# A change to a kernel

A Trainium2 kernel in raw Bass. Each change is traced through the code before it is run; then its result is given, and at the end why.

## The inputs

From the reference program:

~~~python
kernel_name = 'mk_recurrent_d2_jaxref_r8_dc5f8d'
~~~

The reference program's inputs, by name, type and shape:

~~~text
L0_attn_x: float32 [2, 1024, 128]
L0_attn_WQ: float32 [128, 128]
L0_attn_WK: float32 [128, 128]
L0_attn_WV: float32 [128, 128]
L0_attn_WO: float32 [128, 128]
L0_ffn_gate: float32 [128, 8]
L0_ffn_experts_w1: float32 [8, 128, 512]
L0_ffn_experts_w2: float32 [8, 512, 128]
L0_ffn_experts_w3: float32 [8, 128, 512]
L1_attn_W_omega: float32 [128, 128]
L1_attn_b_omega: float32 [128]
L1_attn_log_scale: float32 [128]
L1_attn_ln_gamma: float32 [512]
L1_attn_ln_beta: float32 [512]
L1_attn_W1: float32 [256, 512]
L1_attn_b1: float32 [256]
L1_attn_W2: float32 [128, 256]
L1_attn_b2: float32 [128]
L1_ffn_router_w: float32 [128, 8]
L1_ffn_w0_kernel: float32 [8, 128, 688]
L1_ffn_w1_kernel: float32 [8, 128, 688]
L1_ffn_wo_kernel: float32 [8, 688, 128]
~~~

## The kernel

This version passes the check below. Parts that the changes do not touch are left out, as marked.

~~~python
from contextlib import ExitStack
import numpy as np
import concourse.bass as bass
from concourse import mybir
ALU = mybir.AluOpType
ACT = mybir.ActivationFunctionType
F32 = mybir.dt.float32
BF16 = mybir.dt.bfloat16
I32 = mybir.dt.int32
I16 = mybir.dt.int16
AX_X = mybir.AxisListType.X
P = 128
B, S, D = 2, 1024, 128
T = B * S
NT = T // P
H, DK = 16, 8
HG = 4
NG = B * (H // HG)
QT = S // P
E = 8
I0 = 512
NB0 = 2 * T // P + E - 1
XB0, YB0 = 8, 4
XLOOPS = NB0 // XB0
assert NB0 % XB0 == XB0 - 1 and XB0 % YB0 == 0
KR = 9 * DK
# ... lines 27 to 29 left out
HT = 6
TW = 64
HS = [(125 * k, 125 if k < 4 else 124) for k in range(HT - 1)] + [(H1 - TW, TW)]
HD = [slice(0, hn) for _, hn in HS[:-1]] + [slice(0, P)]
HP = [slice(0, hn) for _, hn in HS[:-1]] + [slice(P - TW, P)]
ROW = D + 2
BIG = 3.0e38
EPS = 1e-5
W_META, ID_META = D, D + 1
SCALE = float(DK) ** -0.5
C_ID, C_UP, C_LT, C_SEL, C_K128, C_BLK, C_SLOT, C_DUMP = 0, 128, 256, 384, 392, 408, 448, 576
C_GRP = 608
C_W = 624
TWO_PI = 2.0 * float(np.pi)
# ... lines 44 to 46 left out
ROUND = 12582912.0
PI_DOWN = 3.1415925
HALF_PI = float(np.float32(np.pi / 2))
def heads_of(j, n):
    if n > 256:
        return (j,)
    if n > 128:
        return (j, j + 1) if j % 2 == 0 else ()
    return tuple(range(HG)) if j == 0 else ()
STAGES = [(half, kt) for half in range(2) for kt in range(QT // 2 * half + QT // 2)]
NS = len(STAGES)
def exp_steps(stage):
    half, kt = STAGES[stage]
    heads = [heads_of(j, 512 - max(0, P * kt - 512 * half)) for j in range(HG)]
    return [("exp", stage, h) for h in heads if h]
def max_steps(g, i):
    steps = []
    for j in range(HG):
        for half in range(2 if i >= QT // 2 else 1):
            heads = heads_of(j, min(512, (i + 1) * P - 512 * half))
            if heads:
                steps.append(("p1", g, heads, i, half))
    return steps
def exp_units(stages):
    return sum(len(exp_steps(r)) for r in range(stages))
EXP_UNITS = exp_units(NS)
TALL = 96
CHOICE_STEPS = 13
POSITION_STEPS = 22
SPREAD_BANK = (1, 3, 0, 2)
SCATTER_AT, SCATTER_EVERY = 3 * EXP_UNITS + 20, 3
EXPERTS_AT = (6, 3)
MIDDLE = {2: [("attn_turn", 0)], 4: [("attn_turn", 1)], 7: [("attn_out", 0)], 9: [("attn_out", 1)],
          16: [("combine", 0)], 19: [("combine", 1)], 21: [("gate", 0), ("gate", 1)], 25: [("finish", 0)], 26: [("finish", 1)],
          28: [("norm", 0)], 32: [("norm", 1)], 36: [("x_turn", 0)], 38: [("x_turn", 1)], 41: [("logits1",)]}
MAX_TILES = ((3, 0, 2, 1), (7, 4, 6, 5))
OPENING, LEAD, ROW_DELAY = 22, 40, 3
def maxima_stream():
    steps, due = [], []
    def count(step):
        steps.append(step)
        for d in due:
            d[0] -= 1
        while due and due[0][0] <= 0:
            steps.append(due.pop(0)[1])
# ... lines 92 to 101 left out
def routing_step(k, pair):
    turn, rest = divmod(EXP_UNITS * (k - 1) + pair, 2)
    if k < 1 or not rest:
        return []
    if turn < CHOICE_STEPS:
        return [("choice",)]
    if turn == CHOICE_STEPS + 1:
        return [("counts",)]
    return [("position",)] if CHOICE_STEPS + 2 <= turn < CHOICE_STEPS + 2 + POSITION_STEPS else []
# ... lines 111 to 113 left out
    def maxima(upto):
        part = []
        while place[0] < len(stream) and (place[1] < upto or stream[place[0]][0] not in ("p1", "pad")):
            step = stream[place[0]]
            place[0] += 1
            place[1] += step[0] in ("p1", "pad")
            if step[0] != "pad":
                part.append(step)
        return part
# ... lines 123 to 155 left out
def value_steps(k, r):
    if r % 2 == 0:
        return []
    if r == 1:
        return [("pv", k - 1, NS - 2), ("pv", k - 1, NS - 1), ("evac", k - 1, 1)] if k > 0 else []
    if k == NG:
        return []
    return [("pv", k, r - 3), ("pv", k, r - 2)] + ([("evac", k, 0)] if r - 2 == QT // 2 - 1 else [])
PLANS = all_plans()
def build(nc, x, WQ, WK, WV, WO, gate, w1, w2, w3, WomT, b_om, log_scale, gamma, beta, W1T, b1, W2T, b2,
          router, w0k, w1k, wok, consts, pos_rows, ids, pad_rows, spread_rows, out):
    x_t = x.rearrange("b (n p) d -> p (b n) d", p=P)
    out_t = out.rearrange("b (n p) d -> p (b n) d", p=P)
    qscr = nc.dram_tensor("q_parts", (P, 3, T), BF16, kind="Internal").ap()
    kscr = nc.dram_tensor("k_parts", (P, 3, 3, T), BF16, kind="Internal").ap()
    xs0 = nc.dram_tensor("slots0", (NB0 * P, ROW), F32, kind="Internal").ap()
    dest1 = nc.dram_tensor("dest1", (SLOTS1 + 2 * T, 1), I32, kind="Internal").ap()
    ys = [nc.dram_tensor("results0", (2 * T + NB0 * P, D), F32, kind="Internal").ap(),
          nc.dram_tensor("results1", (2 * T + SLOTS1, D), F32, kind="Internal").ap()]
    with ExitStack() as ctx:
        def sb(name, shape, dt=F32):
            return ctx.enter_context(nc.sbuf_tensor(name, shape, dt))
        def sem(name):
            return ctx.enter_context(nc.semaphore(name))
        C = sb("C", [P, C_W])
# ... lines 181 to 202 left out
        AW, MW = 101 * 256, 66 * 256
        arena = sb("arena", [P, AW + MW])
        def region(at, words, dt=F32):
            a = arena[:, at:at + words]
            return a if dt is F32 else a.bitcast(dt)
        QK = region(0, 12288, BF16).rearrange("p (s j o t) -> p s j o t", s=3, j=HG, o=2)
# ... lines 209 to 214 left out
        V = region(20480, NT * H * 9).rearrange("p (n h d) -> p n h d", n=NT, h=H)
        OT = region(22784, 1024)
        mrow = region(23808, 1024, BF16).rearrange("p (s t) -> p s t", s=2)
        MP = region(24832, 1024, BF16).rearrange("p (s m c) -> p s m c", s=2, m=32)
# ... lines 219 to 239 left out
        ya = region(A2, 2048).rearrange("p (n d) -> p n d", d=D)
        yb = region(A2 + 2048, 2048).rearrange("p (n d) -> p n d", d=D)
        x1 = region(A2 + 4096, 2048).rearrange("p (n d) -> p n d", d=D)
        s_sb = region(A2 + 6144, 2048).rearrange("p (n d) -> p n d", d=D)
# ... lines 244 to 249 left out
        W2T_sb = region(13440, 256).rearrange("p (c o) -> p c o", c=2)
# ... lines 251 to 268 left out
        h1g = region(8192, 4096).rearrange("p (o t) -> p o t", o=2)
        banks = ctx.enter_context(nc.psum_tensor("banks", [P, 8, 512], F32))
        psE = banks[:, 0:4, :].rearrange("p (s a) c -> p s (a c)", s=2)
        psM = banks[:, 4:6, :]
# ... lines 273 to 275 left out
        O = banks[:, 7, :]
        turned_in, mixed = banks[:, 4, 0:P], banks[:, 5, 0:D]
        names = """sum_ps sum_sb ld_const bc_done rows_in half_ready sqrt0_in sqrt0_out ld_spread stacked_done sel_ps sel_a sel_d ld_proj ld_moe0 ld_posr ld_L1 pads_in pads1_in xn_ready xT_ps xT_sb proj_ps
# ... lines 279 to 283 left out
            rb_sb h1_ps h1_pre h1_act h2_ps s1_done out_done dve_chain route_op gates_exp gates_d v_ones
            r_done p2_done mem_set zero_o x2_done wg_ps wg_done el_done sqrt_in sqrt_out
            y1_done disp_ps disp_sb oh_ready dest_in sin_done u1_ps g1_ps hid1_done act1_done gate_zero tail_zero xn1_ready aT0_sb xT0_sb"""
        Z = {n: sem(n) for n in names.split()}
# ... lines 288 to 299 left out
        def chain(eng, name):
            count = [0]
            def link(ins):
                count[0] += 1
                ins.then_inc(Z[name], 1)
                eng.wait_ge(Z[name], count[0])
            return link
        def over_tiles(a):
            return a.unsqueeze(1).to_broadcast([P, NT, E])
        def over_experts(a):
            return a.unsqueeze(2).to_broadcast([P, NT, E])
        @block.sync
        def _(sp):
# ... lines 313 to 322 left out
            for s in range(3):
                for rows_at, o, value in ((slice(KR, P), 0, 0), (slice(KR, TALL), 1, 0), (slice(TALL, P), 1, 2)):
                    sp.dma_start(fill[rows_at, s, :, o, :],
                                 bass.AP(spread_rows.tensor, (3 * HG * DK + value) * 2 * HG * KR,
# ... lines 327 to 330 left out
            def store_parts(b):
                cols = slice(b * S, (b + 1) * S)
                sp.wait_ge(Z["rem_done"], 4 * (b + 1))
                sp.dma_start(qscr[:, :, cols], parts_q[:, :, cols]).then_inc(qk_store[b], 16)
                for a in range(3):
                    sp.dma_start(kscr[:, a, :, cols], parts_k[:, :, cols]).then_inc(qk_store[b], 16)
            def load_group(g):
                b, hq = divmod(g, H // HG)
                slot = g % 3
                if g < 3 or g == H // HG:
                    sp.wait_ge(qk_store[b], 64)
                if g >= 3:
# ... lines 343 to 350 left out
            def load_block(c, j):
                sp.dma_start(xb0[:, c, :], xs0[bass.ds(j * P, P), :]).then_inc(xb_in[c], 16)
# ... lines 353 to 355 left out
            def first_blocks():
                sp.wait_ge(Z["scattered"], 16 * 2 * NT)
                for c in range(XB0):
                    load_block(c, c)
            def later_blocks():
                with sp.Fori(0, XLOOPS - 1) as i:
                    for c in range(XB0):
                        sp.wait_ge(Z["y_done"], XB0 * i + c + 1)
                        load_block(c, XB0 * i + c + XB0)
                for c in range(XB0 - 1):
                    sp.wait_ge(Z["y_done"], XB0 * (XLOOPS - 1) + c + 1)
                    load_block(c, XB0 * XLOOPS + c)
            def load_results():
                sp.wait_ge(Z["y_done"], NB0)
                for c in range(YB0):
                    sp.wait_ge(yb_out[c], 16 * ((NB0 - c + YB0 - 1) // YB0))
                for c in range(2):
                    tiles = slice(8 * c, 8 * c + 8)
                    sp.dma_start(ya[:, tiles, :], ys[0][c * S:(c + 1) * S, :].rearrange("(n p) d -> p n d", p=P)).then_inc(ld_y[c], 16)
                    sp.dma_start(yb[:, tiles, :], ys[0][T + c * S:T + (c + 1) * S, :].rearrange("(n p) d -> p n d", p=P)).then_inc(ld_y[c], 16)
                sp.dma_start(x1, x_t).then_inc(Z["ld_posr"], 16)
            for g in range(NG):
                if g == EXPERTS_AT[0] + 1:
# ... lines 379 to 409 left out
            sp.dma_start(vecs[:, 2:6], gamma.rearrange("(c p) -> p c", p=P), allow_slow_non_contiguous=True).then_inc(Z["ld_L1"], 16)
            sp.dma_start(vecs[:, 6:10], beta.rearrange("(c p) -> p c", p=P), allow_slow_non_contiguous=True).then_inc(Z["ld_L1"], 16)
            sp.dma_start(vecs[:, 10:12], b1.rearrange("(c p) -> p c", p=P), allow_slow_non_contiguous=True).then_inc(Z["ld_L1"], 16)
            sp.wait_ge(Z["f_done"], 2)
            sp.dma_start(pscale, bass.AP(pos_rows.tensor, 0, [[0, P], [1, S]])).then_inc(Z["ld_L1"], 16)
            sp.dma_start(rpos, bass.AP(pos_rows.tensor, S, [[0, P], [1, S]])).then_inc(Z["ld_L1"], 16)
            sp.dma_start(iota, bass.AP(pos_rows.tensor, 2 * S, [[0, P], [1, 512]])).then_inc(Z["ld_L1"], 16)
            sp.dma_start(W2T_sb, W2T.rearrange("(c p) o -> p c o", p=P)).then_inc(Z["ld_L1"], 16)
            sp.dma_start(b2_sb, bass.AP(b2.tensor, 0, [[0, P], [1, D]])).then_inc(Z["ld_L1"], 16)
            def load_expert(e):
                s = e % 2
                if e >= 2:
                    sp.wait_ge(Z["g1_ps"], HT * (e - 1))
                sp.dma_start(ew[s][0], w0k[e, :, :]).then_inc(w_in[s], 16)
                sp.dma_start(ew[s][1][:, TW:H1], w1k[e, :, 0:H1 - TW]).then_inc(w_in[s], 16)
                sp.dma_start(ew[s][1][:, 0:TW], w1k[e, :, H1 - TW:H1]).then_inc(w_in[s], 16)
                if e >= 2:
                    sp.wait_ge(Z["ew_free"], e - 1)
                sp.dma_start(ew[s][2][0:125, 0:4, :],
                             wok[e, 0:500, :].rearrange("(k p) m -> p k m", p=125)).then_inc(wo_in[s], 16)
                sp.dma_start(ew[s][2][0:124, 4, :], wok[e, 500:H1 - TW, :]).then_inc(wo_in[s], 16)
                sp.dma_start(ew[s][2][P - TW:P, 5, :], wok[e, H1 - TW:H1, :]).then_inc(wo_in[s], 16)
            for e in range(E):
                load_expert(e)
                if e == 3:
                    sp.wait_ge(Z["scattered"], 16 * 4 * NT)
                    sp.dma_start(dest, dest1[0:SLOTS1, :].rearrange("(p j) o -> p (j o)", p=P)).then_inc(Z["dest_in"], 16)
            for s in range(4):
                sp.wait_ge(y1_out[s], 64 * (E // 4))
            for c in range(2):
                tiles = slice(8 * c, 8 * c + 8)
                sp.dma_start(ya[:, tiles, :], ys[1][c * S:(c + 1) * S, :].rearrange("(n p) d -> p n d", p=P)).then_inc(ld_y1[c], 16)
                sp.dma_start(yb[:, tiles, :], ys[1][T + c * S:T + (c + 1) * S, :].rearrange("(n p) d -> p n d", p=P)).then_inc(ld_y1[c], 16)
            for c in range(4):
                sp.wait_ge(Z["x2_done"], c + 1)
                sp.dma_start(out_t[:, 4 * c:4 * c + 4, :], x1[:, 4 * c:4 * c + 4, :]).then_inc(Z["out_done"], 16)
            sp.wait_ge(Z["out_done"], 64)
        @block.gpsimd
        def _(pool):
            pool.memset(V, 1.0).then_inc(Z["v_ones"], 1)
            pool.memset(mpart[:, :, :], -BIG).then_inc(Z["mem_set"], 1)
            pool.memset(MP, 0.0).then_inc(Z["mem_set"], 1)
            def scatter_rows():
                for a in range(2):
                    for n in range(NT):
                        pool.wait_ge(Z["e_ready"], SCATTER_AT + SCATTER_EVERY * (NT * a + n))
                        pool.indirect_dma_start(xs0, bass.IndirectOffsetOnAxis(ap=posn[:, a, n:n + 1], axis=0),
                                                rows[a][:, n, :], None).then_inc(Z["scattered"], 16)
            def scatter_destinations():
                for a in range(2):
                    pool.wait_ge(Z["routed"], 2 + a)
                    for n in range(NT):
                        if NT * a + n >= 4:
                            pool.wait_ge(Z["hid1_done"], (2 * (NT * a + n) - 4) // 3)
                        pool.indirect_dma_start(dest1, bass.IndirectOffsetOnAxis(ap=posn[:, a, n:n + 1], axis=0),
                                                idt[:, NT * a + n:NT * a + n + 1], None).then_inc(Z["scattered"], 16)
            pool.wait_ge(Z["pads_in"], 16)
            pool.wait_ge(Z["routed"], 1)
            pool.wait_ge(Z["rows_ready"], 1)
            scatter_rows()
            def scatter_results(c, j):
                pool.wait_ge(Z["y_done"], j + 1)
                pool.nop(nofuse=True)
                pool.indirect_dma_start(ys[0], bass.IndirectOffsetOnAxis(ap=yb0[:, c, ID_META:ROW].bitcast(I32), axis=0),
                                        yb0[:, c, 0:D], None).then_inc(yb_out[c], 16)
            with pool.Fori(0, NB0 // YB0) as i:
                for c in range(YB0):
                    scatter_results(c, YB0 * i + c)
            for j in range(NB0 // YB0 * YB0, NB0):
                scatter_results(j % YB0, j)
            pool.wait_ge(Z["pads1_in"], 32)
            pool.wait_ge(Z["pv_done"], NG * NS)
            for s in range(2):
                pool.memset(ew[s][2][0:P - TW, 5, :], 0.0)
            pool.wait_ge(Z["disp_ps"], G1)
            for s in range(2):
                ins = pool.memset(hT1[0:P - TW, s, 5, :], 0.0)
            ins.then_inc(Z["tail_zero"], 1)
            scatter_destinations()
            pool.wait_ge(Z["dest_in"], 16)
            for e in range(E):
                pool.wait_ge(Z["y1_done"], e + 1)
                for m in range(4):
                    pool.indirect_dma_start(
                        ys[1], bass.IndirectOffsetOnAxis(ap=dest[:, 4 * e + m:4 * e + m + 1], axis=0),
                        yb1[:, e % 4, m, :], None).then_inc(y1_out[e % 4], 16)
        @block.scalar
        def _(act):
            def sqrt_of(times):
                tiles = (slice(0, QT), slice(QT, NT), slice(0, NT))[times - 1]
                act.wait_ge(Z["sqrt_in"], times)
                act.activation(rstd[:, 1, tiles], rstd[:, 0, tiles], ACT.Sqrt).then_inc(Z["sqrt_out"], 1)
# ... lines 502 to 505 left out
            def spread_out(copy, u):
                w, half, j = u // 2 % 2, u % 2, u // 4
                act.wait_ge(Z["sel_ps"], u + 1)
                return copy(QK[0:KR, 0, j, w, 512 * half:512 * half + 512], banks[0:KR, SPREAD_BANK[u % 4], :])
            def across_copy(c):
                act.wait_ge(Z["xT_ps"], c + 1)
                act.copy(xnT[:, 512 * c:512 * c + 512], psM[:, 0, :]).then_inc(Z["xT_sb"], 1)
            across_copy(0)
            for c in range(4):
                cols = slice(512 * c, 512 * c + 512)
                for v in (2 * c, 2 * c + 1):
                    part = (parts_q, parts_k)[v % 2]
# ... lines 518 to 526 left out
                act.copy(V[:, 4 * c:4 * c + 4, :, 0:DK],
                         psM[:, 1, :].rearrange("p (n h d) -> p n h d", n=4, h=H)).then_inc(Z["v_sb"], 1)
            for u in range(0, 4 * HG, 2):
                spread_out(act.copy, u).then_inc(Z["sel_a"], 1)
# ... lines 531 to 538 left out
            def x_copy(c, j):
                act.wait_ge(Z["a_ps"], j + 1)
                if not isinstance(j, int) or j >= 2:
                    act.wait_ge(Z["u_ps"], j - 1)
                act.copy(xT0[:, c % 2, :], turned_in).then_inc(Z["a_sb"], 1)
            def silu(c, j):
                act.wait_ge(Z["g_ps"], j + 1)
                if not isinstance(j, int) or j >= 2:
                    act.wait_ge(Z["hid_done"], j - 1)
                act.activation(sg0[:, c % 2, :], psE[:, c % 2, 0:512], ACT.Silu).then_inc(Z["sg_done"], 1)
            w3_of = [act.alloc_register(f"w3_of{c}") for c in range(2)]
            def gather_w3(c, j):
                if not isinstance(j, int) or j >= 2:
                    act.wait_ge(Z["u_ps"], j - 1)
                act.reg_load(w3_of[c % 2], blk_e[0:1, bass.ds(j, 1)])
                e = act.snap(w3_of[c % 2], min_val=0, max_val=E - 1)
                act.copy(w_now[:, c % 2, 1, :], w3_sb[:, bass.ds(e * 512, 512)]).then_inc(Z["w3_now"], 1)
# ... lines 556 to 570 left out
            def gate_half(times, c):
                act.wait_ge(Z["f_done"], 2 * times + c + 1)
                act.activation(ya[:, 8 * c:8 * c + 8, :], ya[:, 8 * c:8 * c + 8, :], ACT.Silu).then_inc(Z["gated"], 1)
            act.wait_ge(qk_store[0], 64)
            act.wait_ge(qk_store[1], 64)
# ... lines 576 to 604 left out
            for c in range(2, 4):
                act.wait_ge(Z["aT_ps"], c - 1)
                act.copy(attnT[:, 512 * c:512 * c + 512], psM[:, c % 2, :]).then_inc(Z["aT_sb"], 1)
            for c in range(2, 4):
                act.wait_ge(Z["s_ps"], c - 1)
                act.copy(s_sb[:, 4 * c:4 * c + 4, :], psM[:, c % 2, :].rearrange("p (n d) -> p n d", d=D)).then_inc(Z["s_done"], 1)
            act.wait_ge(Z["ld_L1"], 16 * 12)
            act.activation(vecs[:, 12:13], vecs[:, 1:2], ACT.Exp).then_inc(Z["el_done"], 1)
            sqrt_of(2)
            for c in range(2, 4):
                act.wait_ge(Z["xT_ps"], 3 + c)
                act.copy(xnT[:, 512 * c:512 * c + 512], psM[:, c % 2, :]).then_inc(Z["xT_sb"], 1)
            act.wait_ge(Z["gates_d"], 2)
            act.activation(rt[:, 1, :, :], rt[:, 1, :, :], ACT.Exp).then_inc(Z["gates_exp"], 1)
            for g in range(G1):
                act.wait_ge(Z["disp_ps"], g + 1)
                act.copy(XT1[:, :, g, :], psM[:, g % 2, :].rearrange("p (e c) -> p e c", e=E)).then_inc(Z["disp_sb"], 1)
            def gelu1(e, k):
                act.wait_ge(Z["g1_ps"], HT * e + k + 1)
                if not isinstance(e, int) or HT * e + k >= 2:
                    act.wait_ge(Z["hid1_done"], HT * e + k - 1)
                act.activation(act1[HP[k], k % 2, :], psE[0:HS[k][1], k % 2, 0:512],
                               ACT.Gelu_apprx_tanh).then_inc(Z["act1_done"], 1)
# ... lines 628 to 663 left out
        def _(dve):
            link = chain(dve, "dve_chain")
            def norm_moments(b):
                for n in range(QT * b, QT * b + QT):
                    ins = dve.bn_stats(stat[:, n, :], x1[:, n, :])
                link(ins)
                for n in range(QT * b, QT * b + QT):
                    ins = dve.bn_aggr(mv[:, n, :], stat[:, n, :])
                link(ins)
                tiles = slice(QT * b, QT * b + QT)
                dve.tensor_scalar(rstd[:, 0, tiles], mv[:, tiles, 1], EPS, None, ALU.add).then_inc(Z["sqrt_in"], 1)
            def norm_rows(b):
                dve.wait_ge(Z["sqrt_out"], b + 1)
                refine(slice(QT * b, QT * b + QT))
                dve.wait_ge(Z["scattered"], 32 * NT)
                dve.wait_ge(Z["rows_ready"], 1)
                for n in range(QT * b, QT * b + QT):
                    ins = dve.tensor_scalar(xn[:, n, :], x1[:, n, :], mv[:, n, 0:1], rstd[:, 2, n:n + 1],
                                            ALU.subtract, ALU.mult)
                ins.then_inc(Z["xn1_ready"], 1)
            def root(var, times):
                dve.tensor_scalar(rstd[:, 0, :], var, EPS, None, ALU.add).then_inc(Z["sqrt_in"], 1)
                dve.wait_ge(Z["sqrt_out"], times)
                refine(slice(0, NT))
            def refine(tiles):
                var, sq, inv, t = (rstd[:, i, tiles] for i in range(4))
                link(dve.reciprocal(inv, sq))
                link(dve.tensor_tensor(t, inv, inv, ALU.mult))
                link(dve.tensor_tensor(t, t, var, ALU.mult))
                link(dve.tensor_scalar(t, t, -0.5, 1.5, ALU.mult, ALU.add))
                link(dve.tensor_tensor(inv, inv, t, ALU.mult))
            def first_max(values, best, onehot, t1, t2):
                link(dve.tensor_reduce(best, values, AX_X, ALU.max))
                link(dve.tensor_tensor(t1, values, over_experts(best), ALU.is_equal))
                link(dve.tensor_tensor(t1, t1, over_tiles(C[:, C_SEL:C_SEL + E]), ALU.mult))
                link(dve.tensor_reduce(t2, t1, AX_X, ALU.max))
                link(dve.tensor_tensor(onehot, t1, over_experts(t2), ALU.is_equal))
            def picked(dst, onehot, values, t):
                link(dve.tensor_tensor(t, onehot, values, ALU.mult))
                link(dve.tensor_reduce(dst, t, AX_X, ALU.add))
            R = [rt[:, i, :, :] for i in range(11)]
# ... lines 705 to 710 left out
            def moments(b):
                tiles = slice(QT * b, QT * b + QT)
                dve.wait_ge(ld_x[b], 16)
                for n in range(QT * b, QT * b + QT):
                    ins = dve.bn_stats(stat[:, n, :], x_in[:, n, :])
                link(ins)
                for n in range(QT * b, QT * b + QT):
                    ins = dve.bn_aggr(mv[:, n, :], stat[:, n, :])
                link(ins)
                dve.tensor_scalar(rstd[:, 0, tiles], mv[:, tiles, 1], EPS, None, ALU.add).then_inc(Z["sqrt0_in"], 1)
            def normalised(b):
                tiles = slice(QT * b, QT * b + QT)
                dve.wait_ge(Z["sqrt0_out"], b + 1)
                refine(tiles)
                for n in range(QT * b, QT * b + QT):
                    ins = dve.tensor_scalar(xn[:, n, :], x_in[:, n, :], mv[:, n, 0:1], rstd[:, 2, n:n + 1],
                                            ALU.subtract, ALU.mult)
                return ins
# ... lines 729 to 767 left out
            def begin(ins):
                begun[0] += 1
                ins.then_inc(Z["route_op"], 1)
            def after():
                dve.wait_ge(Z["route_op"], begun[0])
            def first_max_steps(values, best, onehot, t1, t2):
                yield begin(dve.tensor_reduce(best, values, AX_X, ALU.max))
                after()
                yield begin(dve.tensor_tensor(t1, values, over_experts(best), ALU.is_equal))
                after()
                yield begin(dve.tensor_tensor(t1, t1, over_tiles(C[:, C_SEL:C_SEL + E]), ALU.mult))
                after()
                yield begin(dve.tensor_reduce(t2, t1, AX_X, ALU.max))
                after()
                yield begin(dve.tensor_tensor(onehot, t1, over_experts(t2), ALU.is_equal))
                after()
            def picked_steps(dst, onehot, t):
                yield begin(dve.tensor_tensor(t, onehot, R[5], ALU.mult))
                after()
                yield begin(dve.tensor_reduce(dst, t, AX_X, ALU.add))
                after()
            def choice0():
                yield from first_max_steps(R[0], r_[0], R[2], R[4], r_[4])
                yield begin(dve.scalar_tensor_tensor(R[1], R[2], -BIG, R[0], ALU.mult, ALU.add))
                after()
                yield from first_max_steps(R[1], r_[1], R[3], R[4], r_[4])
                yield dve.tensor_tensor(sel_b[:, 0, :, :], R[2], R[3], ALU.add).then_inc(Z["selb_ready"], 1)
                yield dve.tensor_tensor(r_[2], r_[1], r_[0], ALU.subtract).then_inc(Z["gates_d"], 1)
# ... lines 796 to 841 left out
            def hidden(c, j):
                dve.wait_ge(Z["sg_done"], j + 1)
                dve.wait_ge(Z["u_ps"], j + 1)
                if not isinstance(j, int) or j >= 2:
                    dve.wait_ge(Z["y_ps"], j - 1)
                dve.tensor_tensor(hT0[:, c % 2, :], psE[:, c % 2, 512:1024], sg0[:, c % 2, :],
                                  ALU.mult).then_inc(Z["hid_done"], 1)
            def result(c, j, uses):
                dve.wait_ge(Z["y_ps"], j + 1)
                if not isinstance(uses, int) or uses:
                    dve.wait_ge(yb_out[c % YB0], 16 * uses)
                xb, yb = xb0[:, c % XB0, :], yb0[:, c % YB0, :]
                dve.tensor_scalar(yb[:, 0:D], mixed, xb[:, W_META:ID_META], None, ALU.mult)
                dve.tensor_copy(yb[:, ID_META:ROW].bitcast(I32), xb[:, ID_META:ROW].bitcast(I32)).then_inc(Z["y_done"], 1)
            w1_of = [dve.alloc_register(f"w1_of{c}") for c in range(2)]
            def gather_w1(c, j):
                if not isinstance(j, int) or j >= 2:
                    dve.wait_ge(Z["u_ps"], j - 1)
                dve.reg_load(w1_of[c % 2], blk_e[0:1, bass.ds(j, 1)])
                e = dve.snap(w1_of[c % 2], min_val=0, max_val=E - 1)
                dve.tensor_copy(w_now[:, c % 2, 0, :], w1_sb[:, bass.ds(e * 512, 512)]).then_inc(Z["w1_now"], 1)
# ... lines 863 to 884 left out
            def combine(sem_, value, c):
                tiles = slice(8 * c, 8 * c + 8)
                dve.wait_ge(sem_, value)
                dve.tensor_tensor(ya[:, tiles, :], ya[:, tiles, :], yb[:, tiles, :], ALU.add).then_inc(Z["f_done"], 1)
            def finish(layer, c):
                tiles = slice(4 * c, 4 * c + 4)
                dve.wait_ge(Z["gated"], 2 * layer + c // 2 + 1)
                link(dve.tensor_tensor(ya[:, tiles, :], ya[:, tiles, :], s_sb[:, tiles, :], ALU.mult))
                return dve.tensor_tensor(x1[:, tiles, :], x1[:, tiles, :], ya[:, tiles, :], ALU.add)
# ... lines 894 to 896 left out
            def unit_ready():
                dve.wait_ge(Z["m_ready"], unit + 1)
                return ring_m[unit % 4]
            for k in range(-1, NG + 1):
                for step in PLANS[k]:
# ... lines 902 to 974 left out
                    elif step[0] == "attn_out":
                        c = step[1]
                        dve.tensor_copy(s_sb[:, 4 * c:4 * c + 4, :], unit_ready().rearrange("p (n d) -> p n d", d=D)).then_inc(Z["m_free"], 1)
                        unit += 1
                    elif step[0] == "finish":
# ... lines 980 to 1031 left out
            def pair(a):
                return a.rearrange("p (g i) e -> p g i e", i=2)
# ... lines 1034 to 1070 left out
            def summed_half(c, t, b):
                cols = slice(S * b, S * b + S)
                link(dve.tensor_tensor_scan(t[:, cols], ones_f[:, 0:1].to_broadcast([P, S]), ctxT[:, c, cols], 0.0, ALU.mult, ALU.add))
            def averaged(t):
                tv = t.rearrange("p (b t) -> p b t", b=B)
                link(dve.tensor_tensor(tv, tv, rpos.unsqueeze(1).to_broadcast([P, B, S]), ALU.mult))
            def phase_half(b):
                cols = slice(S * b, S * b + S)
                dve.wait_ge(Z["om_done"], 4)
                link(dve.tensor_tensor_scan(tmpB[:, cols], ones_f[:, 0:1].to_broadcast([P, S]), tmpA[:, cols], 0.0, ALU.mult, ALU.add))
            def phase_less(w):
                link(dve.scalar_tensor_tensor(tmpB, tmpA, -w, tmpB, ALU.mult, ALU.add))
            def first_layer_centred():
                dve.wait_ge(Z["wg_ps"], 1)
                for c in range(4):
                    ins = dve.tensor_tensor(W1g[:, c, :], W1g[:, c, :], psO[:, 512:768], ALU.subtract)
                ins.then_inc(Z["wg_done"], 1)
            def recurrence(e, k):
# ... lines 1089 to 1131 left out
                elif (e, k) == (6, 1):
                    link(dve.tensor_tensor(s_sb, xn, b2_sb.unsqueeze(1).to_broadcast([P, NT, D]), ALU.add))
            def context_norm():
                dve.wait_ge(Z["st_ps"], 1)
                for a in range(2):
                    ins = dve.tensor_copy(r_[a].rearrange("p (c n) -> p c n", c=4),
                                          psO[:, 512 * a:512 * a + 512].rearrange("p (n c r) -> p c n r", n=4, c=4)[:, :, :, 0])
                link(ins)
                link(dve.tensor_tensor(r_[2], r_[0], r_[0], ALU.mult))
                link(dve.tensor_tensor(r_[3], r_[1], r_[2], ALU.subtract))
                root(r_[3], 3)
                for n in range(NT):
                    ins = dve.tensor_scalar(sinT[:, P * n:P * n + P], ident, rstd[:, 2, n:n + 1], None, ALU.mult)
                ins.then_inc(Z["rb_diag"], 1)
            def hidden1(s, e, k):
                dve.wait_ge(Z["act1_done"], HT * e + k + 1)
                if k < HT - 1:
                    dve.wait_ge(Z["u1_ps"], (HT - 1) * e + k + 1)
                if not isinstance(e, int) or e >= 2:
                    dve.wait_ge(Z["ew_free"], e - 1)
                at = 0 if k == HT - 1 else 512
                dve.tensor_tensor(hT1[HP[k], s, k, :], psE[HP[k], k % 2, at:at + 512], act1[HP[k], k % 2, :],
                                  ALU.mult).then_inc(Z["hid1_done"], 1)
            def result1(e):
                dve.wait_ge(Z["ew_free"], e + 1)
                if e >= 4:
                    dve.wait_ge(y1_out[e % 4], 64 * (e // 4))
                dve.tensor_copy(yb1[:, e % 4, :, :], psM[:, e % 2, :].rearrange("p (m d) -> p m d", m=4)).then_inc(Z["y1_done"], 1)
            for e in range(E):
                for k in range(HT):
                    hidden1(e % 2, e, k)
                    recurrence(e, k)
                    if k == 1 and e:
                        result1(e - 1)
            result1(E - 1)
            context_norm()
            def scaled(u):
                c, o = divmod(u, 2)
                cols = slice(512 * c, 512 * c + 512)
                dve.wait_ge(Z["h1_ps"], u + 1)
                dve.wait_ge(Z["rb_sb"], c + 1)
                dve.tensor_tensor(h1g[:, o, cols], psE[:, u % 2, 0:512], cosT[:, cols], ALU.mult).then_inc(Z["h1_pre"], 1)
            def attended(c):
                dve.wait_ge(Z["h2_ps"], c + 1)
                tiles = slice(4 * c, 4 * c + 4)
                dve.tensor_tensor(s_sb[:, tiles, :], psM[:, c % 2, :].rearrange("p (n d) -> p n d", d=D),
                                  s_sb[:, tiles, :], ALU.add).then_inc(Z["s1_done"], 1)
                dve.wait_ge(Z["s1_done"], c + 1)
            def weighted(c):
                tiles = slice(8 * c, 8 * c + 8)
                dve.wait_ge(ld_y1[c], 32)
                for a, y in enumerate((ya, yb)):
                    ins = dve.tensor_tensor(y[:, tiles, :], y[:, tiles, :],
                                            rows[a][:, tiles, W_META:ID_META].to_broadcast([P, 8, D]), ALU.mult)
                link(ins)
                combine(ld_y1[c], 32, c)
            for c in range(4):
                scaled(2 * c)
                scaled(2 * c + 1)
                if c:
                    attended(c - 1)
                if c == 2:
                    weighted(0)
                    weighted(1)
            for c in range(3):
                finish(1, c).then_inc(Z["x2_done"], 1)
            attended(3)
            finish(1, 3).then_inc(Z["x2_done"], 1)
        @block.tensor
        def _(pe):
            def across(n, dst):
                return pe.transpose(dst, xn[:, n, :], ident)
            pe.wait_ge(Z["ld_const"], 32)
            pe.wait_ge(Z["ld_proj"], 64)
            pe.wait_ge(Z["half_ready"], 1)
            def across_chunk(c):
                if c == 2:
                    pe.wait_ge(Z["xn_ready"], 1)
                for n in range(4):
                    ins = across(4 * c + n, psM[:, 0, P * n:P * n + P])
                ins.then_inc(Z["xT_ps"], 1)
            across_chunk(0)
            for c in range(4):
                cols = slice(512 * c, 512 * c + 512)
                pe.wait_ge(Z["xT_sb"], c + 1)
                for v in (2 * c, 2 * c + 1):
                    if v >= 2:
                        pe.wait_ge(Z["r_done"], v - 1)
                    pe.matmul(psE[:, v % 2, 0:512], wqkv[:, v % 2, :], xnT[:, cols], start=True, stop=True).then_inc(Z["proj_ps"], 1)
                if c < 3:
                    across_chunk(c + 1)
                if c:
                    pe.wait_ge(Z["v_sb"], c)
                for n in range(4):
                    ins = pe.matmul(psM[:, 1, P * n:P * n + P], xnT[:, 512 * c + P * n:512 * c + P * n + P], wqkv[:, 2, :],
                                    start=True, stop=True)
                ins.then_inc(Z["v_ps"], 1)
            def counts(l, n, ps):
                pe.wait_ge(Z["selb_ready"], l + 1)
                chosen = sel_b[:, 0:n // 128, :, :].rearrange("p a n e -> p (a n e)")
                pe.matmul(ps[:, 0:n], before_b, chosen, start=True, stop=True)
                pe.matmul(ps[:, 256:256 + n], ones_b, chosen, start=True, stop=True).then_inc(Z["pre_ps"], 1)
# ... lines 1234 to 1249 left out
            def turn_in(c, j, uses):
                pe.wait_ge(xb_in[c % XB0], 16 * uses)
                if not isinstance(j, int) or j >= 1:
                    pe.wait_ge(Z["a_sb"], j)
                pe.transpose(turned_in, xb0[:, c % XB0, 0:D], ident).then_inc(Z["a_ps"], 1)
            expert = [pe.alloc_register(f"expert{c}") for c in range(4)]
            def read_expert(c, j):
                pe.reg_load(expert[c % 4], blk_e[0:1, bass.ds(j, 1)])
            def up(c, j, last=False):
                pe.wait_ge(Z["a_sb"], j + 1)
                for w, (gathered, drained, done) in enumerate((("w1_now", "sg_done", "g_ps"), ("w3_now", "hid_done", "u_ps"))):
                    pe.wait_ge(Z[gathered], j + 1)
                    if not isinstance(j, int) or j >= 2:
                        pe.wait_ge(Z[drained], j - 1)
                    for k in range(4):
                        ins = pe.matmul(psE[:, c % 2, 512 * w + P * k:512 * w + P * k + P], w_now[:, c % 2, w, P * k:P * k + P],
                                        xT0[:, c % 2, :], start=True, stop=True)
                    ins.then_inc(Z[done], 1)
                if not last:
                    read_expert(c + 1, j + 1)
            def down(c, j):
                e = pe.snap(expert[c % 4], min_val=0, max_val=E - 1)
                pe.wait_ge(Z["hid_done"], j + 1)
                if not isinstance(j, int) or j >= 1:
                    pe.wait_ge(Z["y_done"], j)
                for k in range(4):
                    ins = pe.matmul(mixed, hT0[:, c % 2, P * k:P * k + P],
                                    w2_sb[:, bass.ds(e * 512 + k * P, P)], start=(k == 0), stop=(k == 3))
                ins.then_inc(Z["y_ps"], 1)
# ... lines 1279 to 1302 left out
            def unit_free():
                if unit >= 4:
                    pe.wait_ge(Z["m_free"], unit - 3)
                return ring_m[unit % 4]
            pe.wait_ge(Z["rows_in"], 16 * 9)
            for k in range(-1, NG + 1):
                for step in PLANS[k]:
                    if step[0] == "exp":
# ... lines 1311 to 1313 left out
                        n = 512 * half + 512 - q
                        if kt == 0 and heads[0] == 0:
                            pe.wait_ge(mrow_in[half], 64 * (k + 1))
                        if e >= 3:
                            pe.wait_ge(Z["e_free"], e - 2)
                        for at, j in enumerate(heads):
                            ins = pe.matmul(ring_e[e % 3][:, at * n:at * n + n], QK[:, slot, j, 1, P * kt:P * kt + P],
                                            QK[:, slot, j, 0, q:q + n], start=True, stop=kt // 4 != half)
# ... lines 1322 to 1325 left out
                    elif step[0] == "p1":
# ... lines 1327 to 1333 left out
                        ps = unit_free()
                        for at, j in enumerate(heads):
                            ins = pe.matmul(ps[:, at * n:at * n + n], QK[0:TALL, slot, j, 0, P * i:P * i + P],
                                            QK[0:TALL, slot, j, 1, 512 * half:512 * half + n], start=True, stop=len(heads) == 1)
# ... lines 1338 to 1425 left out
            for c in range(2, 4):
                for n in range(4):
                    ins = pe.transpose(psM[:, c % 2, P * n:P * n + P], attn[:, 4 * c + n, :], ident)
                ins.then_inc(Z["aT_ps"], 1)
            for c in range(2, 4):
                pe.wait_ge(Z["aT_sb"], 2)
                for n in range(4):
                    q = P * (4 * c + n)
                    ins = pe.matmul(psM[:, c % 2, P * n:P * n + P], attnT[:, q:q + P], wo_sb, start=True, stop=True)
                ins.then_inc(Z["s_ps"], 1)
            pe.wait_ge(Z["ld_L1"], 16 * 12)
# ... lines 1437 to 1442 left out
            for c in range(2, 4):
                for n in range(4):
                    ins = across(4 * c + n, psM[:, c % 2, P * n:P * n + P])
                ins.then_inc(Z["xT_ps"], 1)
            pe.wait_ge(Z["xT_sb"], 6)
            for n in range(QT, NT):
                ins = pe.matmul(psE[:, 0, E * (n - QT):E * (n - QT) + E], xnT[:, P * n:P * n + P], gate_sb[:, 1, 0:E], start=True, stop=True)
            ins.then_inc(Z["lg_ps"], 1)
            counts(1, 256, psM[:, 1, :])
            pe.wait_ge(Z["ld_L1"], 16 * 12)
            for c in range(4):
# ... lines 1454 to 1460 left out
            for g in range(G1):
# ... lines 1462 to 1464 left out
                for i in range(2):
                    ins = pe.matmul(psM[:, g % 2, :], xn[:, 2 * g + i, :], oh[:, (2 * g + i) % 8, :], start=(i == 0), stop=(i == 1))
                ins.then_inc(Z["disp_ps"], 1)
            pe.wait_ge(Z["om_done"], 4)
            def up1(s, e, k, uses):
                h0, hn = HS[k]
                if k == 0:
                    pe.wait_ge(w_in[s], 48 * uses)
                if e == 0 and k == 0:
                    pe.wait_ge(Z["disp_sb"], G1)
                if not isinstance(e, int) or HT * e + k >= 2:
                    pe.wait_ge(Z["act1_done"], HT * e + k - 1)
                if k == 1 and e:
                    pe.wait_ge(Z["hid1_done"], HT * e)
                if k == HT - 1:
                    pe.matmul(psE[:, k % 2, 0:512], up_tail[s], XT1[:, e, :, :], start=True, stop=True).then_inc(Z["g1_ps"], 1)
                    return
                pe.matmul(psE[0:hn, k % 2, 0:512], ew[s][0][:, h0:h0 + hn], XT1[:, e, :, :], start=True, stop=True).then_inc(Z["g1_ps"], 1)
                if not isinstance(e, int) or HT * e + k >= 2:
                    pe.wait_ge(Z["hid1_done"], HT * e + k - 1)
                pe.matmul(psE[0:hn, k % 2, 512:1024], ew[s][1][:, TW + h0:TW + h0 + hn], XT1[:, e, :, :], start=True, stop=True).then_inc(Z["u1_ps"], 1)
            def down1(s, e):
                pe.wait_ge(wo_in[s], 48 * (e // 2 + 1))
                pe.wait_ge(Z["hid1_done"], HT * (e + 1))
                if e >= 2:
                    pe.wait_ge(Z["y1_done"], e - 1)
                if e == 0:
                    pe.wait_ge(Z["tail_zero"], 1)
                for m in range(4):
                    for k in range(HT):
                        ins = pe.matmul(psM[:, e % 2, P * m:P * m + P], hT1[HD[k], s, k, P * m:P * m + P], ew[s][2][HD[k], k, :],
                                        start=(k == 0), stop=(k == HT - 1))
                ins.then_inc(Z["ew_free"], 1)
            def moments(a, src):
                pe.wait_ge(*((Z["ctx_ready"], 2) if a == 0 else (Z["sq_done"], 4)))
                for f in range(4):
                    for c in range(4):
                        ins = pe.matmul(psO[32 * c:32 * c + 32, 512 * a:512 * a + 512], ones_d[:, 0:32], src[f][:, 512 * c:512 * c + 512],
                                        start=(f == 0), stop=(f == 3))
                ins.then_inc(Z["sum_ps"], 1)
            for e in range(E):
                for k in range(HT):
                    up1(e % 2, e, k, e // 2 + 1)
                    if k == 1 and e:
                        down1((e - 1) % 2, e - 1)
                if e == E - 2:
                    pe.wait_ge(Z["wg_done"], 1)
                    moments(0, [ctxT[:, c, :] for c in range(4)])
            moments(1, [tmpA, tmpB, cosT, sinT])
            down1(1, E - 1)
            for a in range(2):
                pe.wait_ge(Z["sum_sb"], a + 1)
                for n in range(4):
                    ins = pe.transpose(psO[:, 512 * a + P * n:512 * a + P * n + P], sums[:, a, P * n:P * n + P], ident)
            ins.then_inc(Z["st_ps"], 1)
            def spread_scales():
                pe.wait_ge(Z["rb_diag"], 1)
                for c in range(4):
                    if c >= 2:
                        pe.wait_ge(Z["rb_sb"], c - 1)
                    pe.matmul(psO[:, 512 * (c % 2):512 * (c % 2) + 512], ones_f[:, :], sinT[:, 512 * c:512 * c + 512],
                              start=True, stop=True).then_inc(Z["rb_ps"], 1)
            def layer_1(u):
                c, o = divmod(u, 2)
                if u >= 2:
                    pe.wait_ge(Z["h1_pre"], u - 1)
                for f in range(4):
                    ins = pe.matmul(psE[:, u % 2, 0:512], W1g[:, f, P * o:P * o + P], ctxT[:, f, 512 * c:512 * c + 512],
                                    start=(f == 0), stop=(f == 3))
                ins.then_inc(Z["h1_ps"], 1)
            def layer_2(c):
                pe.wait_ge(Z["h1_act"], 2 * c + 2)
                if c >= 2:
                    pe.wait_ge(Z["s1_done"], c - 1)
                for n in range(4):
                    q = P * (4 * c + n)
                    for o in range(2):
                        ins = pe.matmul(psM[:, c % 2, P * n:P * n + P], h1g[:, o, q:q + P], W2T_sb[:, o, :], start=(o == 0), stop=(o == 1))
                ins.then_inc(Z["h2_ps"], 1)
            for c in range(4):
                layer_1(2 * c)
                layer_1(2 * c + 1)
                if c == 0:
                    spread_scales()
                    pe.wait_ge(Z["y1_done"], E)
                if c:
                    layer_2(c - 1)
            layer_2(3)
_INS = ["L0_attn_x", "L0_attn_WQ", "L0_attn_WK", "L0_attn_WV", "L0_attn_WO", "L0_ffn_gate", "L0_ffn_experts_w1",
        "L0_ffn_experts_w2", "L0_ffn_experts_w3", "L1_attn_W_omega", "L1_attn_b_omega", "L1_attn_log_scale",
        "L1_attn_ln_gamma", "L1_attn_ln_beta", "L1_attn_W1", "L1_attn_b1", "L1_attn_W2", "L1_attn_b2",
        "L1_ffn_router_w", "L1_ffn_w0_kernel", "L1_ffn_w1_kernel", "L1_ffn_wo_kernel"]
_TURNED = {"L1_attn_W_omega", "L1_attn_W1", "L1_attn_W2"}
def shape_constants():
    p = np.arange(P)
    n = np.arange(NT)
    c = np.zeros((P, C_W), np.float32)
    c[:, C_ID:C_ID + P] = np.eye(P)
    c[:, C_UP:C_UP + P] = np.where(p[None, :] > p[:, None], -BIG, 0.0)
    c[:, C_LT:C_LT + P] = p[:, None] < p[None, :]
    c[:, C_SEL:C_SEL + E] = E - np.arange(E)
    c[:, C_K128:C_K128 + 16] = P * np.arange(16)
    c[:, C_BLK:C_BLK + NB0] = np.arange(NB0)
    slot = np.arange(E)[None, :] * C1 + 1 + 0 * n[:, None]
    c[:, C_SLOT:C_SLOT + NT * E] = slot.reshape(-1)[None, :]
    for a in range(2):
        c[:, C_DUMP + NT * a:C_DUMP + NT * (a + 1)] = SLOTS1 + a * T + n[None, :] * P + p[:, None]
    g = n * G1 // NT
    c[:, C_GRP:C_GRP + NT] = (g % 2) * 2048 + g // 2 - 1.0 / 16.0
    t = np.arange(1, S + 1, dtype=np.float64)
    pos = np.stack([1.0 / np.sqrt(t), 1.0 / t, t]).astype(np.float32)
    ids = np.concatenate([n[None, :] * P + p[:, None], T + n[None, :] * P + p[:, None],
# ... lines 1577 to 1588 left out
def kernel(**inputs):
# ... lines 1590 to 1595 left out
    def give(name, a):
        a = _np.ascontiguousarray(a)
        arrays[f"in_{name}_dram"] = a
        args[name] = nc.dram_tensor(f"in_{name}_dram", a.shape, _mybir.dt.from_np(a.dtype), kind="ExternalInput").ap()
# ... lines 1600 to 1604 left out
    out = nc.dram_tensor("out_0_dram", (B, S, D), _mybir.dt.float32, kind="ExternalOutput").ap()
# ... lines 1606 to 1611 left out
~~~

## The check

Each version is built for the chip and then run in the instruction-level simulator with its race detector on. The run must end, and the outputs must be finite and agree with the reference within bounds. A version can fail by a data race, a semaphore race, a deadlock, NaN or inf, wrong values, a read of memory that it has not written, or a refusal by the build. The simulator fills memory that was never written with NaN and refuses most reads of bytes that still belong to an earlier tile.

## Change 1, to the kernel above

~~~diff
--- before.py
+++ after.py
@@ -440,10 +440,10 @@
                 tiles = slice(8 * c, 8 * c + 8)
                 sp.dma_start(ya[:, tiles, :], ys[1][c * S:(c + 1) * S, :].rearrange("(n p) d -> p n d", p=P)).then_inc(ld_y1[c], 16)
                 sp.dma_start(yb[:, tiles, :], ys[1][T + c * S:T + (c + 1) * S, :].rearrange("(n p) d -> p n d", p=P)).then_inc(ld_y1[c], 16)
-            for c in range(4):
-                sp.wait_ge(Z["x2_done"], c + 1)
-                sp.dma_start(out_t[:, 4 * c:4 * c + 4, :], x1[:, 4 * c:4 * c + 4, :]).then_inc(Z["out_done"], 16)
-            sp.wait_ge(Z["out_done"], 64)
+            for i, (t0, t1) in enumerate(((0, 4), (4, 8), (8, 12), (12, 14), (14, 16))):
+                sp.wait_ge(Z["x2_done"], i + 1)
+                sp.dma_start(out_t[:, t0:t1, :], x1[:, t0:t1, :]).then_inc(Z["out_done"], 16)
+            sp.wait_ge(Z["out_done"], 16 * 5)
         @block.gpsimd
         def _(pool):
             pool.memset(V, 1.0).then_inc(Z["v_ones"], 1)
@@ -1185,18 +1185,29 @@
                                             rows[a][:, tiles, W_META:ID_META].to_broadcast([P, 8, D]), ALU.mult)
                 link(ins)
                 combine(ld_y1[c], 32, c)
-            for c in range(4):
-                scaled(2 * c)
-                scaled(2 * c + 1)
-                if c:
-                    attended(c - 1)
-                if c == 2:
-                    weighted(0)
-                    weighted(1)
-            for c in range(3):
+            def last_half(i):
+                tiles = slice(12 + 2 * i, 14 + 2 * i)
+                dve.wait_ge(Z["h2_ps"], 4 + i)
+                link(dve.tensor_tensor(s_sb[:, tiles, :], psM[:, 1, 256 * i:256 * i + 256].rearrange("p (n d) -> p n d", d=D),
+                                       s_sb[:, tiles, :], ALU.add))
+                link(dve.tensor_tensor(ya[:, tiles, :], ya[:, tiles, :], s_sb[:, tiles, :], ALU.mult))
+                dve.tensor_tensor(x1[:, tiles, :], x1[:, tiles, :], ya[:, tiles, :], ALU.add).then_inc(Z["x2_done"], 1)
+            for u in range(4):
+                scaled(u)
+            weighted(0)
+            attended(0)
+            scaled(4)
+            weighted(1)
+            scaled(5)
+            attended(1)
+            scaled(6)
+            for c in range(2):
                 finish(1, c).then_inc(Z["x2_done"], 1)
-            attended(3)
-            finish(1, 3).then_inc(Z["x2_done"], 1)
+            scaled(7)
+            attended(2)
+            finish(1, 2).then_inc(Z["x2_done"], 1)
+            for i in range(2):
+                last_half(i)
         @block.tensor
         def _(pe):
             def across(n, dst):
@@ -1540,7 +1551,8 @@
                     q = P * (4 * c + n)
                     for o in range(2):
                         ins = pe.matmul(psM[:, c % 2, P * n:P * n + P], h1g[:, o, q:q + P], W2T_sb[:, o, :], start=(o == 0), stop=(o == 1))
-                ins.then_inc(Z["h2_ps"], 1)
+                    if n == 3 or (c, n) == (3, 1):
+                        ins.then_inc(Z["h2_ps"], 1)
             for c in range(4):
                 layer_1(2 * c)
                 layer_1(2 * c + 1)
~~~

### Trace

1. The hunks in order.
   - SP: the output store becomes five DMAs over tiles (0,4), (4,8), (8,12), (12,14), (14,16), waiting for `x2_done` 1 to 5; the final wait is `out_done` 80.
   - DVE: new `last_half(i)` reads `psM[:, 1, 256*i:256*i+256]`, updates `s_sb`, `ya`, `x1` tiles 12+2i to 14+2i, and increments `x2_done`.
   - DVE: the tail is reordered. `weighted(0)` and `weighted(1)` move earlier, `finish(1,0)` and `finish(1,1)` come before `scaled(7)`, and `attended(3)` and `finish(1,3)` go.
   - PE: `layer_2` increments `h2_ps` at n == 3, and also at (c, n) == (3, 1).

2. Do the store counts agree? DVE increments `x2_done` in `finish(1,0)`, `finish(1,1)`, `finish(1,2)`, `last_half(0)`, `last_half(1)`: values 1 to 5. The fourth store takes x1 tiles 12 and 13, written by `last_half(0)` before value 4. The fifth takes 14 and 15 before value 5. Five DMAs times 16 give 80, equal to the final wait, and only the full sum is waited for. This closes.

3. Do the `h2_ps` values agree? For c = 0, 1, 2 only n == 3 increments, giving 1, 2, 3. For c = 3, n == 1 gives 4 and n == 3 gives 5. `ins` at the increment is the o == 1 matmul of that n, so both matmuls of the group are covered, and matmuls complete in program order. `attended(0..2)` wait for 1, 2, 3; `last_half` waits for 4 and 5. No value means less than it should for the bytes read.

4. Shapes in `last_half`: i = 0 reads columns 0 to 255 of bank 5, n = 0, 1, which are tiles 12 and 13; i = 1 reads columns 256 to 511, tiles 14 and 15. The view is [P, 2, 128] on all sides. The first operation has one PSUM input and one SBUF input, which is legal on VectorE.

5. Is anything read on the same engine before it lands? `s_sb` is written through `link`, then `ya` through `link`, then x1 is updated. Both links wait for completion. The removed `finish(1,3)` carried `gated` >= 2+1+1 = 4; `finish(1,2)` has 2*1 + 2//2 + 1 = 4 and stands before `last_half` on DVE. The removed `attended(3)` carried `h2_ps` 4 and the self-wait `s1_done` 4. The first is replaced, the second is done by `link`. In the printed code `layer_2(3)` waits only for `s1_done` 2, so losing value 4 starves nobody there.

6. Does the new order deadlock PE against DVE? PE runs L1(0), L1(1), scales, L1(2) after `h1_pre` 1, L1(3) after 2, layer_2(0). DVE has done scaled 0 to 3 and then waits for `ld_y1[0]`, which depends on the scatters of `y1_done` values that `result1(E - 1)` finished earlier. `attended(0)` needs layer_2(0), issued before L1(4). `scaled(4)` needs L1(4), whose wait is `h1_pre` 3. `attended(1)` needs layer_2(1), issued after L1(5), which waits for `h1_pre` 4. `scaled(6)` needs L1(6), wait `h1_pre` 5. L1(7) waits for 6. `attended(2)` needs layer_2(2), with `s1_done` 1 and `h1_act` 6. No cycle between these two.

7. Does ACT close a cycle? `finish(1,0)` now waits for `gated` 3 before `scaled(7)` supplies `h1_pre` 8. `gate_half(1,0)` waits for `f_done` 3, which `weighted(0)` gives early. Where ACT calls it relative to the last hidden activations lies in the lines left out (628 to 663). If it came after the eighth activation, there would be a hang; the printed lines do not show this, so it stays an open risk.

8. Do the earlier `weighted` calls touch anything live? They read ya and yb after `ld_y1[c]` 32, the full count of two DMAs, and `combine` follows `link`. Their bytes start at A2, with the same wait as before. `finish(1,1)` uses tiles 4 to 7, inside gated half 0, and `finish(1,2)` uses half 1. This closes.

9. What of bank 5 during `layer_2(3)`? `psM = banks[:, 4:6, :]`, so `psM[:, 1, :]` is bank 5, 512 fp32, exactly 2 KiB per partition. PE writes:
   - n = 0: columns 0 to 127
   - n = 1: columns 128 to 255, then `h2_ps` 4
   - n = 2: columns 256 to 383
   - n = 3: columns 384 to 511, then `h2_ps` 5

   Between value 4 and the matmuls for n = 2 there is no wait on PE. DVE's `last_half(0)` waits for value 4 and reads columns 0 to 255 of bank 5. The columns are disjoint, but bank and partitions 0 to 127 are the same. The Trainium skill's page on PSUM says that a TensorE write and a VectorE read in one bank and quadrant at once raise PSUM_COLLISION, even at disjoint columns, and that colliding reads return wrong data; it asks for guarding by bank, not by address.

10. Does another line order them? The n = 2, 3 matmuls depend on `h1_act` 8 and `s1_done` 2, both met before n = 0 was issued. DVE signals nothing that PE awaits afterwards. On the DVE side the last wait is `h2_ps` 4. So four matmuls into bank 5 are unordered with the read. In the old code `attended(3)` waited for the increment after n = 3, which kept bank 5 quiet. The ordering is gone.

11. Can timing hide it? After `scaled(7)`, DVE does `attended(2)` and the two operations of `finish(1,2)`, each of 512 fp32 per partition, (512+151)/0.96 = 691 ns by the tensor_tensor formula, so about 2 us. Meanwhile ACT does one activation of about 0.6 us, then PE runs eight fp32 matmuls. Their span may well reach the DVE read, but overlap is not certain. An ordering-based detector flags the pair whatever the timing.

12. Do the `start=True` matmuls of n = 2 harm columns 0 to 255? They clear written-bits of bank 5, not data, and the groups for n = 0, 1 are already finished. Values are unharmed by the flag; only concurrent access matters.

13. Weighing: counts, shapes, same-engine hazards and stores close. The unseen ACT order leaves a possible hang. The fault in the printed lines is bank 5, read by VectorE after `h2_ps` 4 while TensorE still writes n = 2 and 3. The forecast is a data race in the form of a PSUM bank conflict.

Verdict before the run: it fails with a data race (chance of passing: 18 in 100).

### Result

The version failed with a data race.

~~~text
PsumBankConflict: PSUM bank conflict (core 0): DVE READ(banks) and the earlier PE WRITE(banks) both use PSUM bank 5, partitions 0-31, and nothing orders them: the earlier instruction is PE instruction #2923 and engine DVE is only synchronized with PE instructions through #2919.
Prior Instruction I-8785 :  PE Matmult out=[dt.float32@banks_set+2944:[[4096, 128], [1, 128]]] in=[dt.float32@arena_set+13568:[[42752, 128], [1, 128]], dt.float32@arena_set+12160:[[42752, 128], [1, 128]]] start_tensor_calc=False stop_tensor_calc=True tile_size=(128, 128) tile_position=(0, 0)  update:S[h2_ps]++1
Current Instruction I-4458 : DVE TensorTensor wait:S[h2_ps]>=4 out=[dt.float32@arena_set+33536:[[42752, 128], [1, 256]]] in=[dt.float32@banks_set+2560:[[4096, 128], [1, 256]], dt.float32@arena_set+33536:[[42752, 128], [1, 256]]] op=AluOpType.add  update:S[dve_chain]++1
~~~

## Trying a fix

Step 9 found it. Offset 2944 is bank 5, column 384: PE #2923 is n = 3's closing matmul, while `h2_ps` 4 covers only #2919, n = 1's. The halves need separate banks; bank 1 is idle after `hidden1`, so no PE wait is added.

~~~diff
--- before.py
+++ after.py
@@ -1189,5 +1189,6 @@
                 tiles = slice(12 + 2 * i, 14 + 2 * i)
                 dve.wait_ge(Z["h2_ps"], 4 + i)
-                link(dve.tensor_tensor(s_sb[:, tiles, :], psM[:, 1, 256 * i:256 * i + 256].rearrange("p (n d) -> p n d", d=D),
+                ps = psE[:, 0, 768:1024] if i else psM[:, 1, 0:256]
+                link(dve.tensor_tensor(s_sb[:, tiles, :], ps.rearrange("p (n d) -> p n d", d=D),
                                        s_sb[:, tiles, :], ALU.add))
                 link(dve.tensor_tensor(ya[:, tiles, :], ya[:, tiles, :], s_sb[:, tiles, :], ALU.mult))
@@ -1551,5 +1552,6 @@
                     q = P * (4 * c + n)
                     for o in range(2):
-                        ins = pe.matmul(psM[:, c % 2, P * n:P * n + P], h1g[:, o, q:q + P], W2T_sb[:, o, :], start=(o == 0), stop=(o == 1))
+                        ps = psE[:, 0, 512 + P * n:512 + P * n + P] if c == 3 and n >= 2 else psM[:, c % 2, P * n:P * n + P]
+                        ins = pe.matmul(ps, h1g[:, o, q:q + P], W2T_sb[:, o, :], start=(o == 0), stop=(o == 1))
                     if n == 3 or (c, n) == (3, 1):
                         ins.then_inc(Z["h2_ps"], 1)
~~~

After `h2_ps` 4 PE writes only bank 1, while DVE reads bank 5; `last_half(1)` reads bank 1 after value 5. Bank 1's earlier readers are the `hidden1` calls, covered by `hid1_done` in `down1` and by `y1_done` E. Counts stay unchanged. The reported DVE read stands behind `scaled(7)` and the early `finish` calls, which speaks against the hang feared in step 7. An unseen user of bank 1 or a waiter on `s1_done` 4 remains a small risk. Chance of passing: 91 in 100.

The patched version passed the check.

The patched version was not run on a chip. It cures the fault: the two halves use different banks, no wait is added, and the early start of `last_half(0)` stays. "The halves need separate banks" is too strong, since a PE wait for the first half's read would also do. "bank 1 is idle after `hidden1`" rests partly on left-out lines. "Bank 1's earlier readers are the `hidden1` calls" names only the last printed ones: layer 0's `hidden` reads that bank too, at an even `c`.

## Why change 1 failed

The rule that decides is on the Trainium skill's PSUM page: accesses by two engines to one bank and quadrant must be ordered, disjoint columns included. Before the change, `attended(3)` waited for the increment after the last matmul, which kept the bank quiet. A chip would be harmed whenever the two overlap: that page measured the collision error and wrong data in the reads. Whether they overlap here was not tried on a chip.

The trace in hindsight. The forecast was right. Steps 9 and 10 decided it, and they hold.

Step 11 rests partly on a guess: the "about 0.6 us" for the activation fits immediate operands (186 + 0.833*512, about 613 ns), but the call is not printed, and a pointer bias would give about 707 ns. The verdict did not need it.

Step 7 left open whether ACT reaches `gate_half(1, 0)` before its last hidden activation, on lines left out. The patched version keeps `finish(1, 0)` before `scaled(7)` on DVE and ends its run, so no hang arises there in the simulator.

To carry over. When a completion increment is moved to the middle of a series of matmuls so that VectorE or ScalarE can start early, check whether the later matmuls write the same PSUM bank and quadrant that it accesses, even at other columns. If they do, order them against that access or move them to another bank. If they are moved, check that the other engines' last accesses to that bank are waited for.
